# A change to a kernel

A Trainium2 kernel in raw Bass. Each change is traced through the code before it is run; then its result is given, and at the end why.

## The inputs

From the reference program:

~~~python
kernel_name = 'mk_hybrid_d2_jaxref_r8_579e51'
~~~

The reference program's inputs, by name, type and shape:

~~~text
L0_attn_a_x: float32 [2, 1024, 128]
L0_attn_a_W_in: float32 [128, 512]
L0_attn_a_conv_w: float32 [256, 1, 4]
L0_attn_a_conv_b: float32 [256]
L0_attn_a_W_dt: float32 [256, 256]
L0_attn_a_b_dt: float32 [256]
L0_attn_a_W_B: float32 [256, 64]
L0_attn_a_W_C: float32 [256, 64]
L0_attn_a_D: float32 [256]
L0_attn_a_W_out: float32 [256, 128]
L0_attn_b_Q: float32 [128, 64]
L0_attn_b_K: float32 [128, 64]
L0_attn_b_V: float32 [128, 64]
L0_attn_b_O: float32 [128, 64]
L0_ffn_wqkv: float32 [2, 128, 1536]
L0_ffn_q_scale: float32 [2, 64]
L0_ffn_k_scale: float32 [2, 64]
L0_ffn_wo: float32 [2, 512, 128]
L0_ffn_ln_g: float32 [2, 128]
L0_ffn_ln_b: float32 [2, 128]
L0_ffn_w1: float32 [2, 128, 682]
L0_ffn_b1: float32 [2, 682]
L0_ffn_w2: float32 [2, 341, 128]
L0_ffn_b2: float32 [2, 128]
L1_attn_a_Wq: float32 [128, 128]
L1_attn_a_bq: float32 [128]
L1_attn_a_Wk: float32 [128, 128]
L1_attn_a_bk: float32 [128]
L1_attn_a_Wv: float32 [128, 128]
L1_attn_a_bv: float32 [128]
L1_attn_a_Wo: float32 [128, 128]
L1_attn_a_bo: float32 [128]
L1_attn_b_Wq: float32 [16, 128, 64]
L1_attn_b_Wk: float32 [16, 128, 64]
L1_attn_b_Wv: float32 [16, 128, 64]
L1_attn_b_Wp: float32 [1024, 128]
L1_attn_b_bp: float32 [128]
L1_attn_b_rel_table: float32 [33, 16]
L1_ffn_weights: float32 [128, 128]
L1_ffn_scale: float32 [128]
L1_ffn_bias: float32 [128]
~~~

## The kernel

This version passes the check below. Parts that the changes do not touch are left out, as marked.

~~~python
from contextlib import ExitStack
import numpy as np
import concourse.bass as bass
from concourse import mybir
from concourse.alu_op_type import AluOpType as ALU
ACT = mybir.ActivationFunctionType
F32 = mybir.dt.float32
BF16 = mybir.dt.bfloat16
AX_X = mybir.AxisListType.X
ds = bass.ds
P = 128
B, S = 2, 1024
GW = 512
NG = B * S // GW
GB = S // GW
NT = B * S // P
TB = S // P
EPS = 1e-5
# ... lines 19 to 29 left out
DEPTH, HEADS, DH, WINDOW = 2, 8, 64, 64
CH = HEADS // 2
HID = 341
HC = 3
# ... lines 34 to 38 left out
RH, RD = 16, 8
REL = 16
NEAR = P + REL
# ... lines 42 to 48 left out
def build(nc, ins, out, last=99):
    ctx = ExitStack()
    with ctx:
# ... lines 52 to 59 left out
        def sb(name, shape, dt=F32):
            return ctx.enter_context(nc.sbuf_tensor(name, shape, dt))
        def sem(name):
            return ctx.enter_context(nc.semaphore(name))
        ps = ctx.enter_context(nc.psum_tensor("ps", [P, 8, GW], F32))
        bank = [ps[:, i, :] for i in range(8)]
        parts = nc.dram_tensor("parts", (6, B * P, S), BF16, kind="Internal").ap()
        bias_rows = nc.dram_tensor("bias_rows", (16, P + NEAR), F32, kind="Internal").ap()
        xT = sb("xT", [P, B, S])
        nT = sb("nT", [P, B, S])
# ... lines 70 to 75 left out
        cols = sb("cols", [P, 4])
# ... lines 77 to 79 left out
        def gate(eng, extra=0):
# ... lines 81 to 84 left out
        def group(t, g):
            return t[:, g // GB, (g % GB) * GW:(g % GB + 1) * GW]
# ... lines 87 to 130 left out
                        .then_inc(self.rstd_ready, 1)
        ln_x = Layernorm("ln", xT, nT)
# ... lines 133 to 140 stand in the diff
            sp.dma_start(identb[:, :], ins["identb"]).then_inc(const_loaded, 16)
            sp.dma_start(meanw[:, :], ins["meanw"]).then_inc(const_loaded, 16)
            sp.dma_start(headw[:, :], ins["headw"]).then_inc(const_loaded, 16)
        def load_pe(pe):
            pe.wait_ge(const_loaded, 64)
            pe.wait_ge(in_loaded, 16)
            for t in range(NT):
                mm = pe.transpose(bank[t // 4][:, (t % 4) * P:(t % 4 + 1) * P], xin[:, t, :], ident[:, :])
                if t % 4 == 3:
                    mm.then_inc(xpose_ready, 1)
# ... lines 151 to 164 stand in the diff
            ("xct", [P, HALVES, B, P]), ("uu", [P, B, INNER]), ("ee", [P, B, INNER]),
            ("dtt", [P, B, INNER]), ("dtx", [P, B, INNER]), ("bcs", [P, B, P]), ("bct", [P, 2 * B, P]),
# ... lines 167 to 169 left out
        w_dbc = wm[:, WM_DBC:WM_OUT].rearrange("p (h n) -> p h n", h=HALVES)
        w_out = wm[:, WM_OUT:WM_V].rearrange("p (h n) -> p h n", h=HALVES)
# ... lines 172 to 183 stand in the diff
        NY = NL + 3
        class Mamba:
            def sp(self, sp):
                for dst, src in ((wm[:, :], ins["wm"]), (qmat[:, :, :], ins["qmat"]), (gmask[:, :, :], ins["gmask"]),
                                 (bdt[:, :], ins["b_dt"].partition_broadcast(P))):
                    sp.dma_start(dst, src).then_inc(mw_loaded, 16)
            def pe(self, pe):
# ... lines 191 to 203 left out
                with pe.Fori(0, TB) as c:
                    pe.wait_ge(xct_ready, HALVES * (c + 1))
                    pe.wait_ge(h_done, 2 * c)
# ... lines 207 to 317 left out
            def dve(self, v):
# ... lines 319 to 333 left out
                with v.Fori(0, TB) as c:
# ... lines 335 to 356 left out
                    for i in range(1, NY - 1):
                        v.wait_ge(y_ready, NY * c + i + 1)
                        v.wait_ge(e_ready, NQ * c + i)
                        if i == 1:
                            v.wait_ge(y_used, (NY - 1) * c + 1)
                        v.tensor_tensor(tv[:, i % 3, :, :], ev[:, (i - 1) % 3, :, :],
                                        bank[i % 3][:, :].rearrange("p (b i) -> p b i", b=B), ALU.mult).then_inc(y_used, 1)
                        v.wait_ge(y_used, (NY - 1) * c + i + 1)
                        v.wait_ge(acc_done, (NY - 2) * c + i - 1)
                        v.tensor_tensor(ya[:, :, :], ya[:, :, :], tv[:, i % 3, :, :], ALU.add).then_inc(acc_done, 1)
                    v.wait_ge(e_ready, NQ * c + NQ)
                    v.tensor_tensor(hst[0:STATE, :, :], hst[0:STATE, :, :], ev[0:STATE, (NQ - 1) % 3, :, :], ALU.mult)\
                        .then_inc(h_done, 1)
                    v.wait_ge(h_done, 2 * c + 1)
                    v.wait_ge(y_ready, NY * c + NY)
                    v.tensor_tensor(hst[0:STATE, :, :], hst[0:STATE, :, :],
                                    bank[(NY - 1) % 3][0:STATE, :].rearrange("p (b i) -> p b i", b=B), ALU.add)\
                        .then_inc(h_done, 1)
                    v.wait_ge(h_done, 2 * c + 2)
                    v.wait_ge(yt_ready, c + 1)
                    for h in range(HALVES):
                        v.scalar_tensor_tensor(tv[:, h, :, 0:P], xc[:, h, :, ds(c * P, P)], conv_v[:, h, 5:6],
                                               bank[3][:, h * B * P:(h + 1) * B * P].rearrange("p (b t) -> p b t", b=B),
                                               ALU.mult, ALU.add).then_inc(out_done, 1)
                        v.wait_ge(out_done, 4 * c + 2 * h + 1)
                        v.tensor_tensor(zs[:, h, :, ds(c * P, P)], zs[:, h, :, ds(c * P, P)], tv[:, h, :, 0:P], ALU.mult)\
# ... lines 383 to 389 stand in the diff
            ("vc", [P, NT, 2, P]), ("qm", [P, 2, B * S]), ("kk", [P, B, S]), ("oT", [P, CH, B * S]),
            ("pt", [P, 3, 2, BAND]), ("rd", [P, 2, GW]), ("ab", [P, 2, 4, GW]), ("cq", [P, 2, 2, GW]),
            ("rv", [P, 2, 2, GW]), ("gl", [P, HC, GW]), ("uh", [P, HC, GW]), ("maskb", [P, 2, BAND], BF16))
# ... lines 393 to 399 left out
        class Transformer:
            def __init__(self, name):
# ... lines 402 to 404 left out
                self.preset = sem(name + "_preset")
                self.shifted = sem(name + "_shifted")
                self.wc_ready = sem(name + "_wc_ready")
                self.proj_ready = sem(name + "_proj_ready")
# ... lines 409 to 415 left out
                self.v_ready = sem(name + "_v_ready")
                self.v_copied = sem(name + "_v_copied")
                self.sim_ready = sem(name + "_sim_ready")
                self.exp_done = sem(name + "_exp_done")
                self.pv_ready = sem(name + "_pv_ready")
                self.rd_done = sem(name + "_rd_done")
                self.o_done = sem(name + "_o_done")
# ... lines 423 to 425 left out
                self.gelu_done = sem(name + "_gelu_done")
# ... lines 427 to 433 stand in the diff
                with sp.Fori(k * DEPTH, (k + 1) * DEPTH) as l:
# ... lines 435 to 437 left out
            def pool(self, p, k):
                p.memset(qm[DH:P, 0, :], 0.0).then_inc(self.preset, 1)
                p.memset(qm[0:DH, 1, :], 0.0).then_inc(self.preset, 1)
                p.wait_ge(self.preset, 5 * k + 2)
                p.memset(vc[:, :, :, :], 1.0).then_inc(self.preset, 1)
                p.wait_ge(self.preset, 5 * k + 3)
                for b in range(B):
                    p.memset(hT[DH:P, b, 0:1], 0.0).then_inc(self.preset, 1)
                p.wait_ge(self.preset, 5 * k + 5)
                with p.Fori(k * DEPTH, (k + 1) * DEPTH) as l:
                    with p.Fori(0, CH) as c:
                        n = l * CH + c
                        p.wait_ge(self.wl_loaded, 16 * l + 16)
                        p.wait_ge(self.v_ready, 4 * n)
                        p.tensor_copy(wc[:, :, :], wl_qkv[:, :, ds(c * P, P)]).then_inc(self.wc_ready, 1)
# ... lines 453 to 460 left out
            def pe(self, pe, k):
# ... lines 462 to 464 left out
                with pe.Fori(k * DEPTH, (k + 1) * DEPTH) as l:
                    with pe.Fori(0, CH) as c:
# ... lines 467 to 469 left out
                        def project(g):
                            if g == 0:
                                pe.wait_ge(self.exp_done, 16 * n)
                            for j, (w, bk) in enumerate(((1, 1), (0, 0), (3, 3), (2, 2))):
                                if g == 0 and j == 2:
                                    pe.wait_ge(self.o_done, 8 * n)
                                if g > 0:
                                    pe.wait_ge(self.ab_done, 16 * n + 4 * (g - 1) + j + 1)
                                pe.matmul(bank[bk][:, :], wc[:, w, :], group(hT, g), start=True, stop=True)\
                                    .then_inc(self.proj_ready, 1)
                        def values(g):
                            pe.wait_ge(self.v_copied, 4 * n + (g - 1 if g >= 2 else 0))
                            for t in range(4 * g, 4 * g + 4):
                                b, t0 = t // TB, (t % TB) * P
                                mm = pe.matmul(bank[6 + g % 2][:, (t % 4) * P:(t % 4 + 1) * P],
                                               hT[:, b, t0:t0 + P], wc[:, 4, :], start=True, stop=True)
                            mm.then_inc(self.v_ready, 1)
# ... lines 487 to 505 left out
                        def attend(t):
# ... lines 507 to 516 left out
                            for h in range(2):
                                first = min(w, GW - j * P)
                                mm = pe.matmul(bank[2 + 2 * h + g % 2][:, j * P:j * P + first], vc[:, t, h, :],
                                               pt[:, t % 3, h, 0:first], start=t % TB == 0, stop=j == 3,
                                               skip_group_check=True)
                                if spill:
                                    mm = pe.matmul(bank[2 + 2 * h + (g + 1) % 2][:, 0:w - first], vc[:, t, h, :],
                                                   pt[:, t % 3, h, first:w], start=True, stop=False,
                                                   skip_group_check=True)
# ... lines 526 to 571 left out
            def act(self, a, k):
                ln_x.act(a, 1 + 2 * k)
                with a.Fori(k * DEPTH, (k + 1) * DEPTH) as l:
                    with a.Fori(0, CH) as c:
# ... lines 576 to 590 left out
                        def values(g):
                            a.wait_ge(self.v_ready, 4 * n + g + 1)
                            v4 = vc[:, 4 * g:4 * g + 4, :, :].rearrange("p t h (x d) -> p t (h x) d", d=DH)
                            a.activation(v4[:, :, 0:4:3, :],
                                         bank[6 + g % 2][:, :].rearrange("p (t h d) -> p t h d", t=4, h=2),
                                         ACT.Copy).then_inc(self.v_copied, 1)
# ... lines 597 to 624 left out
                    for g in range(NG):
                        for j in range(HC):
                            a.wait_ge(self.hid_ready, 2 * HC * (NG * l + g) + j + 1)
                            a.wait_ge(self.u_done, HC * (NG * l + g - 1) + j + 1 if g else HC * NG * l)
                            a.activation(gl[:, j, :], bank[3 + j][:, :], ACT.Gelu,
                                         bias=vec[:, V_B1 + HC + j:V_B1 + HC + j + 1]).then_inc(self.gelu_done, 1)
# ... lines 631 to 633 left out
            def dve(self, v, k):
# ... lines 635 to 641 left out
                with v.Fori(k * DEPTH, (k + 1) * DEPTH) as l:
                    v.wait_ge(self.wl_loaded, 16 * l + 16)
                    shift()
                    with v.Fori(0, CH) as c:
# ... lines 646 to 672 left out
                        for g in range(NG):
                            v.wait_ge(self.pv_ready, 16 * n + 4 * g + 4)
                            for h in range(2):
                                num, bk = slice(h * DH, (h + 1) * DH), bank[2 + 2 * h + g % 2]
                                v.wait_ge(self.rd_done, 12 * n + 3 * g + 3)
                                v.tensor_tensor(oT[num, ds(c, 1), g * GW:(g + 1) * GW].rearrange("p a t -> p (a t)"),
                                                bk[num, :], rd[num, g % 2, :], ALU.mult).then_inc(self.o_done, 1)
                    for g in range(NG):
                        v.wait_ge(self.wo_ready, NG * l + g + 1)
                        v.tensor_tensor(group(nT, g), group(nT, g), bank[g][:, :], ALU.add).then_inc(self.wo_added, 1)
# ... lines 683 to 686 left out
                    for g in range(NG):
                        for j in range(HC):
# ... lines 689 to 691 left out
                            v.scalar_tensor_tensor(uh[:, j, :], bank[j][:, :], vec[:, V_B1 + j:V_B1 + j + 1],
                                                   gl[:, j, :], ALU.add, ALU.mult).then_inc(self.u_done, 1)
                        v.wait_ge(self.out_ready, NG * l + g + 1)
                        v.scalar_tensor_tensor(group(nT, g), bank[6 + g % 2][:, :], vec[:, V_B2:V_B2 + 1],
# ... lines 696 to 702 stand in the diff
            eng.wait_ge(stage_done, 4 * l + 4 * (g.n + 1))
        def end_layers(eng):
            gates[eng.engine].n += DEPTH
# ... lines 706 to 724 stand in the diff
                self.bmf = None if not bias else self.oT[:, 0:2, :].rearrange("p a t -> p (a t)")[
                    :, 0:2 * npairs * NEAR].rearrange("p (h q) -> p h q", q=NEAR)
                self.call = LN_CALLS[name]
                self.before = 1 if bias else 0
                self.loaded = sem(name + "_loaded")
                self.tab_loaded = sem(name + "_tab_loaded") if bias else None
                self.vrow_set = sem(name + "_vrow_set") if bias else None
                self.vrow_stored = sem(name + "_vrow_stored") if bias else None
                self.bmf_loaded = sem(name + "_bmf_loaded") if bias else None
                self.preset = sem(name + "_preset")
# ... lines 735 to 741 stand in the diff
                self.v_copied = per_pass["v_copied"]
                self.max_done = sem(name + "_max_done")
                self.row_ready = sem(name + "_row_ready")
# ... lines 745 to 758 stand in the diff
                    for h in range(self.nh):
                        for half in range(GB):
                            for j in range(4 * (half + 1)):
                                out.append((unit, b, h, half, j, max(j * P, half * GW), (half + 1) * GW))
                            unit += 1
                return out
            def loop(self, eng):
                return eng.Fori(0, self.np) if self.np > 1 else ExitStack()
            def sp(self, sp):
                name = self.name
                for dst, src in ((self.w[:, :, :], "w"), (self.wp[:, :, :], "wp"), (self.bp[:, :], "bp")):
                    sp.dma_start(dst, ins[name + "_" + src]).then_inc(self.loaded, 16)
                sp.dma_start(self.cmask[:, :, :], ins["cmask"]).then_inc(self.loaded, 16)
                if self.bias:
                    sp.dma_start(self.tab[:, :], ins[name + "_tab"]).then_inc(self.tab_loaded, 16)
                    sp.wait_ge(self.vrow_set, 3)
                    sp.dma_start(bias_rows, self.vrow[:, :]).then_inc(self.vrow_stored, 16)
                    sp.wait_ge(self.vrow_stored, 16)
                    for h in range(2 * self.np):
                        src = bass.AP(bias_rows.tensor, h * (P + NEAR), [[1, P], [1, NEAR]])
                        sp.dma_start(self.bmf[:, h, :], src).then_inc(self.bmf_loaded, 16)
                with self.loop(sp) as c:
# ... lines 781 to 824 stand in the diff
                with self.loop(pe) as c:
                    n = 0 if self.np == 1 else c
                    m = n + self.before
# ... lines 828 to 853 stand in the diff
                        w = (i + 1) * P
                        for a in range(0, w, GW):
                            e = min(w, a + GW)
                            pe.matmul(bank[2 * (r % 3) + a // GW][:, 0:e - a], q, self.kb[:, b * S + a:b * S + e],
                                      start=True, stop=e < w, skip_group_check=True)
# ... lines 859 to 874 stand in the diff
                        mm = pe.matmul(bank[4 + unit % 4][:, q0 - half * GW:q1 - half * GW],
                                       self.vc[:, b * TB + j, h, :], self.pt[:, s % 4, 0:q1 - q0],
                                       start=j == 0, stop=j == 4 * (half + 1) - 1, skip_group_check=True)
                        mm.then_inc(self.pv_ready, 1)
                    for s, (unit, b, h, half, j, q0, q1) in enumerate(steps):
# ... lines 880 to 892 stand in the diff
                                    mm = pe.matmul(o[:, lo - q0:hi - q0], self.cmask[:, 2, :],
                                                   self.bmc[:, part, h, lo - j * P:hi - j * P], start=False,
                                                   stop=part == 1, skip_group_check=True)
# ... lines 896 to 902 left out
                pe.wait_ge(self.o_done, units * self.np)
                pe.wait_ge(self.exp_done, ns * self.np)
                for g in range(NG):
                    for c in range(self.np):
                        mm = pe.matmul(bank[g], self.wp[:, c, :], self.oT[:, c, g * GW:(g + 1) * GW],
                                       start=c == 0, stop=c == self.np - 1)
# ... lines 909 to 940 stand in the diff
                        a.wait_ge(self.pv_ready, ns * n + last[unit] + 1)
                        a.wait_ge(self.o_done, units * n + max(unit - 1, 0))
                        a.activation(self.rd[num, unit % 2, :], bank[4 + unit % 4][den, :], ACT.Ln)\
                            .then_inc(self.rd_done, 1)
                        a.wait_ge(self.rd_done, 2 * (units * n + unit) + 1)
# ... lines 946 to 948 left out
                    for s, (unit, b, h, half, j, q0, q1) in enumerate(steps):
                        a.wait_ge(self.score_ready, ns * n + s + 1)
                        a.wait_ge(self.pv_ready, ns * n + max(s - 3, 0))
                        a.activation(self.pt[:, s % 4, 0:q1 - q0], bank[s % 4][:, 0:q1 - q0], ACT.Exp,
                                     scale=self.scale).then_inc(self.exp_done, 1)
# ... lines 954 to 958 left out
            def dve(self, v):
                nh, steps = self.nh, self.steps()
                units, ns, nr = B * nh * GB, len(self.steps()), B * nh * TB
                last = {}
                for s, st in enumerate(steps):
                    last[st[0]] = s
                ln_x.dve(v, self.call)
                v.wait_ge(self.loaded, 64)
                if self.bias:
                    v.wait_ge(self.tab_loaded, 16)
                    v.wait_ge(self.vrow_set, 1)
                    v.tensor_scalar(self.vrow[:, P - 1:P - 1 + REL], self.tab[:, 0:REL], self.tab[:, REL:REL + 1],
                                    1.0 / self.scale, ALU.subtract, ALU.mult).then_inc(self.vrow_set, 1)
                    v.wait_ge(self.bmf_loaded, 16 * 2 * self.np)
                    v.tensor_copy(self.bm[:, 0, :, :], self.bmf[:, :, :]).then_inc(self.bm_ready, 1)
                    v.wait_ge(self.bm_ready, 1)
                    v.tensor_tensor(self.bm[:, 1, :, :], self.bmf[:, :, :], self.bm[:, 0, :, :], ALU.subtract)\
                        .then_inc(self.bm_ready, 1)
                    v.wait_ge(self.bm_ready, 2)
                with self.loop(v) as c:
                    n = 0 if self.np == 1 else c
                    m = n + self.before
# ... lines 981 to 986 stand in the diff
                        v.tensor_reduce(self.mx[:, r:r + 1], ps[:, 2 * (r % 3):2 * (r % 3) + 2, :]
                                        .rearrange("p a b -> p (a b)")[:, 0:(i + 1) * P], AX_X, ALU.max)\
                            .then_inc(self.max_done, 1)
# ... lines 990 to 995 stand in the diff
                        v.wait_ge(self.rd_done, 2 * (units * n + unit) + 2)
                        dst = self.oT[num, ds(c, 1) if self.np > 1 else slice(0, 1), (b * GB + half) * GW:(b * GB + half + 1) * GW]
                        v.tensor_tensor(dst.rearrange("p a t -> p (a t)"), bank[4 + unit % 4][num, :],
                                        self.rd[num, unit % 2, :], ALU.mult).then_inc(self.o_done, 1)
# ... lines 1000 to 1013 stand in the diff
                sp.dma_start(self.w[:, :], ins["sl_w"]).then_inc(self.loaded, 16)
                sp.dma_start(self.vec[:, :], ins["sl_v"]).then_inc(self.loaded, 16)
            def pe(self, pe, k):
# ... lines 1017 to 1019 left out
                for g in range(NG):
                    pe.matmul(bank[g], self.w[:, :], group(nT, g), start=True, stop=True).then_inc(self.ready, 1)
# ... lines 1022 to 1025 left out
            def dve(self, v, k):
# ... lines 1027 to 1029 left out
                v.tensor_scalar(self.w[:, :], self.w[:, :], -1.0, None, ALU.add).then_inc(self.signed, 1)
                ln_x.dve(v, self.call(k))
                for g in range(NG):
                    v.wait_ge(self.ready, NG * k + g + 1)
                    v.tensor_scalar(self.t[:, g, :], bank[g], self.vec[:, 0:1], self.vec[:, 1:2], ALU.mult, ALU.add)\
                        .then_inc(self.scaled, 1)
                    v.wait_ge(self.scaled, NG * k + g + 1)
# ... lines 1037 to 1043 stand in the diff
        class Rope:
            NU = B * RH // 4
            NS = GB * TB
# ... lines 1047 to 1133 left out
            def pool(self, p):
# ... lines 1135 to 1150 left out
                def values(u, par):
                    p.wait_ge(self.v_ready, B * TB)
                    p.tensor_copy(self.vc[:, par, :, :, 0:8], self.vall[:, ds(u, 1), :, :]
                                  .rearrange("p a j (h d) -> p (a j) h d", d=8)).then_inc(self.vc_ready, 1)
# ... lines 1155 to 1162 left out
            def pe(self, pe):
# ... lines 1164 to 1181 left out
                def row(u, par, k):
                    h, i, half = k // (TB * GB), k // GB % TB, k % GB
                    if k == 0:
                        pe.wait_ge(self.unit_loaded[par], 8 * 13 * (u - par + 2))
                    pe.wait_ge(self.max_done, self.NROW * u + max(k - 1, 0))
                    pe.matmul(bank[4 + k % 2], self.qs[:, par, h, i * P:(i + 1) * P],
                              self.ks[:, par, h, half * GW:(half + 1) * GW], start=True, stop=True)\
                        .then_inc(self.row_ready, 1)
# ... lines 1190 to 1197 left out
                def step(u, par, more):
                    pe.wait_ge(self.maxima_loaded, 16 * (u + 1))
                    pe.wait_ge(self.vc_ready, u + 1)
                    def attend(s):
# ... lines 1202 to 1205 left out
                        for h in range(4):
                            mm = pe.matmul(bank[6][32 * h:32 * h + 32, :], self.vc[:, par, j, h, :],
                                           self.pt[:, (2 * s + h // 2) % 4, h % 2, :], start=j == 0, stop=j == TB - 1,
                                           skip_group_check=True)
# ... lines 1210 to 1299 left out
            def dve(self, v):
# ... lines 1301 to 1330 left out
                def rows(u, k0, k1):
# ... lines 1332 to 1384 left out
        def _(sp):
# ... lines 1386 to 1398 left out
        def _(eng):
# ... lines 1400 to 1406 left out
        def _(eng):
# ... lines 1408 to 1413 left out
        def _(eng):
# ... lines 1415 to 1421 left out
        def _(eng):
# ... lines 1423 to 1465 left out
def rope_tables():
# ... lines 1467 to 1470 left out
    rows = lambda a: np.tile(np.repeat(a, 2, axis=1).T, (RH, 1))
# ... lines 1472 to 1479 left out
def pack(a):
# ... lines 1481 to 1503 left out
    bq, bk = f("L1_attn_a_bq"), f("L1_attn_a_bk")
# ... lines 1505 to 1529 left out
~~~

## The check

Each version is built for the chip and then run in the instruction-level simulator with its race detector on. The run must end, and the outputs must be finite and agree with the reference within bounds. A version can fail by a data race, a semaphore race, a deadlock, NaN or inf, wrong values, a read of memory that it has not written, or a refusal by the build. The simulator fills memory that was never written with NaN and refuses most reads of bytes that still belong to an earlier tile. The race detector takes semaphore waits and drains, with what follows from them, as order. Queue order serves between TensorE's matmuls and transposes, except in the row-tile case below; on another engine it does not order a compute instruction's write after an earlier compute instruction's read, whatever the distance. It also counts as data races, when nothing orders them, two engines on one PSUM bank and 32-partition quadrant, reads included; two matmuls from different row tiles of one tiling mode into one bank and quadrant; and two Pool instructions in which different Q7 cores both read or both write the same 16 partitions, the cores being counted from each operand's start partition. A wait on an engine's compute instruction covers its earlier compute instructions. Most reads of SBUF or PSUM bytes last written under another tensor's name are refused, padding included.

## Change 1, to the kernel above

~~~diff
--- before.py
+++ after.py
@@ -133,8 +133,7 @@
         LN_CALLS = {"mamba": 0, "t1": 1, "ca": 2, "t2": 3, "ra": 4, "s1": 5, "cm": 6, "s2": 7}
         xin, = scope(("xin", [P, NT, P]))
         in_loaded, const_loaded = sem("in_loaded"), sem("const_loaded")
-        cols_set = sem("cols_set")
-        xpose_ready, xpose_used = sem("xpose_ready"), sem("xpose_used")
+        xpose_ready = sem("xpose_ready")
         def load_sp(sp):
             sp.dma_start(ident[:, :], ins["ident"]).then_inc(const_loaded, 16)
             sp.dma_start(xin[:, :, :], ins["x"].rearrange("b (t p) f -> p (b t) f", p=P)).then_inc(in_loaded, 16)
@@ -151,14 +150,14 @@
         def load_dve(v):
             for g in range(NG):
                 v.wait_ge(xpose_ready, g + 1)
-                v.tensor_copy(group(xT, g), bank[g][:, :]).then_inc(xpose_used, 1)
+                v.tensor_copy(group(xT, g), bank[g][:, :])
         def load_act(a):
             a.preload_act_table_set(LN_EXP)
         def load_pool(p):
-            p.memset(cols[:, 0:1], EPS).then_inc(cols_set, 1)
-            p.memset(cols[:, 1:2], 2.0 ** -60).then_inc(cols_set, 1)
-            p.memset(cols[:, 3:4], 0.0).then_inc(cols_set, 1)
-            p.memset(cols[:, 2:3], 15.0 * float(np.log(2.0))).then_inc(cols_set, 1)
+            p.memset(cols[:, 0:1], EPS)
+            p.memset(cols[:, 1:2], 2.0 ** -60)
+            p.memset(cols[:, 3:4], 0.0)
+            p.memset(cols[:, 2:3], 15.0 * float(np.log(2.0)))
         (zs, xi, xc, wm, qmat, gmask, bdt, xct, uu, ee, dtt, dtx, bcs, bct, gt, gm, ev, xv, tv, hst, ya) = scope(
             ("zs", [P, HALVES, B, S]), ("xi", [P, HALVES, B, S + TAPS - 1]), ("xc", [P, HALVES, B, S]),
             ("wm", [P, WM_N]), ("qmat", [P, NL + 3, P]), ("gmask", [P, NL + 1, P]), ("bdt", [P, INNER]),
@@ -172,12 +171,12 @@
         conv_v = wm[:, WM_V:WM_N].rearrange("p (h n) -> p h n", h=HALVES)
         (mw_loaded, pads_set, in_ready, x_copied, z_copied, conv_done, silu_done, xct_ready, dbc_ready,
          u_ready, sp_done, bcs_ready, dt_ready, dtx_ready, bct_psum, bct_ready, g_psum, gt_ready, gm_ready,
-         q_ready, e_ready, x_ready, y_ready, y_used, acc_done, h_done, yt_ready, out_done, mo_ready, mo_added) = [
+         q_ready, e_ready, x_ready, y_ready, y_used, acc_done, h_done, yt_ready, out_done, mo_ready) = [
             sem("m_" + n) for n in (
                 "mw_loaded pads_set in_ready x_copied z_copied conv_done silu_done xct_ready dbc_ready "
                 "u_ready sp_done bcs_ready dt_ready dtx_ready bct_psum bct_ready g_psum gt_ready gm_ready "
                 "q_ready e_ready x_ready y_ready y_used acc_done h_done yt_ready out_done mo_ready "
-                "mo_added").split()]
+                "").split()]
         QSTEPS = [Q_IN] + list(range(NL)) + [Q_END, Q_ALL]
         NQ = len(QSTEPS)
         NX = NL + 1
@@ -383,7 +382,7 @@
                             .then_inc(out_done, 1)
                 for g in range(NG):
                     v.wait_ge(mo_ready, g + 1)
-                    v.tensor_tensor(group(xT, g), group(xT, g), bank[g][:, :], ALU.add).then_inc(mo_added, 1)
+                    v.tensor_tensor(group(xT, g), group(xT, g), bank[g][:, :], ALU.add)
         mamba = Mamba()
         (rot, wl, wc, hT, vc, qm, kk, oT, pt, rd, ab, cq, rv, gl, uh, maskb) = scope(
             ("rot", [P, 4, S]), ("wl", [P, WL_N]), ("wc", [P, 5, P]), ("hT", [P, B, S + 1]),
@@ -427,7 +426,6 @@
                 self.u_done = sem(name + "_u_done")
                 self.out_ready = sem(name + "_out_ready")
                 self.out_added = sem(name + "_out_added")
-                self.summed = sem(name + "_summed")
             def sp(self, sp, g0, k):
                 sp.dma_start(rot[:, :, :], ins["rot"]).then_inc(self.tab_loaded, 16)
                 sp.dma_start(maskb[:, :, :], ins["maskb"]).then_inc(self.tab_loaded, 16)
@@ -696,7 +694,7 @@
                                                group(nT, g), ALU.add, ALU.add).then_inc(self.out_added, 1)
                     layer_gate(v, l - k * DEPTH)
                 end_layers(v)
-                v.tensor_tensor(xT[:, :, :], xT[:, :, :], nT[:, :, :], ALU.add).then_inc(self.summed, 1)
+                v.tensor_tensor(xT[:, :, :], xT[:, :, :], nT[:, :, :], ALU.add)
         def layer_gate(eng, l):
             g = gates[eng.engine]
             eng.drain().then_inc(stage_done, 1)
@@ -706,19 +704,19 @@
         tf = Transformer("tf")
         scale7 = float(DH) ** -0.5
         per_pass = {k: sem("c_" + k) for k in (
-            "v_ready v_copied proj_ready mt_psum mt_ready mneg_loaded negm_ready half_ready").split()}
+            "v_ready v_copied proj_ready mt_psum mt_ready negm_ready").split()}
         class Causal:
             def __init__(self, name, npairs, nh, scale, bias):
                 self.name, self.np, self.nh, self.scale, self.bias = name, npairs, nh, scale, bias
                 (self.kk, self.qm, self.kb, self.qb, self.vc, self.oT, self.w, self.wc, self.wp, self.pt,
-                 self.rd, self.mneg, self.mx, self.negm, self.mt, self.cmask, self.ones, self.bm,
+                 self.rd, self.mx, self.negm, self.mt, self.cmask, self.bm,
                  self.vrow, self.tab, self.bp, self.bmc) = scope(*[(name + "_" + k[0],) + k[1:] for k in (
-                     ("kk", [P, B * S]), ("qm", [P, nh, B * S]), ("kb", [P, B * S], BF16),
+                     ("kk", [P, nh, B * S]), ("qm", [P, nh, B * S]), ("kb", [P, B * S], BF16),
                      ("qb", [P, nh, B * S], BF16), ("vc", [P, NT, 2, P]), ("oT", [P, npairs, B * S]),
                      ("w", [P, 3, npairs * P]), ("wc", [P, 3, P]), ("wp", [P, npairs, P]), ("pt", [P, 4, GW]),
-                     ("rd", [P, 2, GW]), ("mneg", [P, B * nh * TB, P], BF16), ("mx", [P, B * nh * TB]),
-                     ("negm", [P, B * nh * TB], BF16), ("mt", [P, P], BF16), ("cmask", [P, 3, P], BF16),
-                     ("ones", [P, P], BF16), ("bm", [P, 2, 2 * npairs, NEAR], BF16),
+                     ("rd", [P, 2, GW]), ("mx", [P, B * nh * TB]),
+                     ("negm", [P, B * nh * TB], BF16), ("mt", [P, P]), ("cmask", [P, 3, P], BF16),
+                     ("bm", [P, 2, 2 * npairs, NEAR], BF16),
                      ("vrow", [2 * npairs, P + NEAR]),
                      ("tab", [2 * npairs, REL + 1]), ("bp", [P, 1]),
                      ("bmc", [P, 2, 2, NEAR], BF16))])
@@ -735,7 +733,8 @@
                 self.v_ready = per_pass["v_ready"]
                 self.wc_ready = sem(name + "_wc_ready") if npairs > 1 else None
                 self.evacuated = sem(name + "_evacuated")
-                self.half_ready = per_pass["half_ready"]
+                self.half0 = sem(name + "_half0")
+                self.half1 = sem(name + "_half1")
                 self.exp_done = sem(name + "_exp_done")
                 self.o_done = sem(name + "_o_done")
                 self.proj_ready = per_pass["proj_ready"]
@@ -745,14 +744,15 @@
                 self.negm_ready = per_pass["negm_ready"]
                 self.mt_psum = per_pass["mt_psum"]
                 self.mt_ready = per_pass["mt_ready"]
-                self.mneg_loaded = per_pass["mneg_loaded"]
+                self.mneg_loaded = sem(name + "_mneg_loaded")
                 self.pv_ready = sem(name + "_pv_ready")
                 self.score_ready = sem(name + "_score_ready")
                 self.out_ready = sem(name + "_out_ready")
                 self.rd_done = sem(name + "_rd_done")
                 self.bm_ready = sem(name + "_bm_ready") if bias else None
                 self.bmc_ready = sem(name + "_bmc_ready") if bias else None
-                self.added = sem(name + "_added")
+                self.rows = [slice(h * DH, (h + 1) * DH) for h in range(nh)]
+                self.extra = [slice((1 - h) * DH, (1 - h) * DH + 1) for h in range(nh)]
             def steps(self):
                 out, unit = [], 0
                 for b in range(B):
@@ -781,44 +781,48 @@
                     n = 0 if self.np == 1 else c
                     m = n + self.before
                     sp.wait_ge(self.mt_ready, m + 1)
-                    k = B * self.nh * TB
-                    sp.dma_start(self.mneg[0:1, :, :], self.mt[0:k, :]).then_inc(self.mneg_loaded, 16)
+                    for h in range(self.nh):
+                        for b in range(B):
+                            k = (b * self.nh + h) * TB
+                            sp.dma_start(self.qm[self.extra[h], h, b * S:(b + 1) * S].rearrange("p (i t) -> (p i) t", t=P),
+                                         self.mt[k:k + TB, :]).then_inc(self.mneg_loaded, 16)
             def pool(self, p):
                 nh = self.nh
-                p.memset(self.ones[:, :], 1.0).then_inc(self.preset, 1)
-                p.memset(self.mneg[:, :, :], 0.0).then_inc(self.preset, 1)
+                for t in (self.qm, self.kk, self.qb, self.kb):
+                    p.memset(t[tuple(slice(None) for _ in t.shape)], 0.0).then_inc(self.preset, 1)
                 p.memset(self.vc[:, :, :, :], 1.0).then_inc(self.preset, 1)
-                p.wait_ge(self.preset, 3)
+                p.wait_ge(self.preset, 5)
                 if self.bias:
                     p.memset(self.vrow[:, 0:P - 1], -1e29).then_inc(self.vrow_set, 1)
                     p.wait_ge(self.vrow_set, 1)
                     p.memset(self.vrow[:, P - 1 + REL:P + NEAR], 0.0).then_inc(self.vrow_set, 1)
-                if self.nh == 2:
-                    if self.bias:
-                        p.wait_ge(self.vrow_set, 3)
-                    p.memset(self.qm[DH:P, 0, :], 0.0).then_inc(self.preset, 1)
-                    p.memset(self.qm[0:DH, 1, :], 0.0).then_inc(self.preset, 1)
-                    p.wait_ge(self.preset, 5)
-                else:
-                    p.memset(self.oT[DH:P, 0, :], 0.0).then_inc(self.preset, 1)
-                    p.wait_ge(self.preset, 4)
+                    p.wait_ge(self.vrow_set, 2)
+                for h in range(nh):
+                    p.memset(self.kk[self.extra[h], h, :], 1.0).then_inc(self.preset, 1)
+                    p.wait_ge(self.preset, 6 + h)
+                if nh == 1:
+                    p.memset(self.oT[:, :, :], 0.0).then_inc(self.preset, 1)
                 with self.loop(p) as c:
                     n = 0 if self.np == 1 else c
                     m = n + self.before
-                    ne = NG * (self.nh + 1)
                     p.wait_ge(self.v_ready, 4 * m)
                     if self.np > 1:
                         p.wait_ge(self.loaded, 64)
                         p.tensor_copy(self.wc[:, :, :], self.w[:, :, ds(c * P, P)]).then_inc(self.wc_ready, 1)
-                    for b in range(B):
-                        p.wait_ge(self.evacuated, ne * n + (b + 1) * ne // B)
-                        cols_ = slice(b * S, (b + 1) * S)
-                        p.tensor_tensor(self.qb[:, :, cols_], self.qm[:, :, cols_],
-                                        cols[:, 3:4].unsqueeze(2).to_broadcast([P, nh, S]), ALU.add).then_inc(self.half_ready, 1)
-                        p.tensor_copy(self.kb[:, cols_], self.kk[:, cols_]).then_inc(self.half_ready, 1)
+                    for g in range(GB, NG):
+                        p.wait_ge(self.evacuated, 2 * nh * (NG * n + g + 1))
+                        for h in range(nh):
+                            r, cols_ = self.rows[h], slice(g * GW, (g + 1) * GW)
+                            if h:
+                                p.wait_ge(self.half1, 2 * nh * (GB * n + g - GB) + 2 * h)
+                            elif g > GB:
+                                p.wait_ge(self.half1, 2 * nh * (GB * n + g - GB))
+                            zero = cols[r, 3:4].to_broadcast([DH, GW])
+                            p.tensor_tensor(self.qb[r, h, cols_], self.qm[r, h, cols_], zero, ALU.add).then_inc(self.half1, 1)
+                            p.tensor_tensor(self.kb[r, cols_], self.kk[r, h, cols_], zero, ALU.add).then_inc(self.half1, 1)
             def pe(self, pe):
                 nh, steps = self.nh, self.steps()
-                units, ns, nr, ne = B * nh * GB, len(self.steps()), B * nh * TB, NG * (self.nh + 1)
+                units, ns, nr, ne = B * nh * GB, len(self.steps()), B * nh * TB, 2 * NG * self.nh
                 ln_x.pe(pe, self.call)
                 pe.wait_ge(self.loaded, 64)
                 pe.wait_ge(ln_x.normed, NG * (self.call + 1))
@@ -828,26 +832,19 @@
                     wc = self.wc if self.np > 1 else self.w
                     if self.np > 1:
                         pe.wait_ge(self.wc_ready, n + 1)
-                    for g in range(NG):
-                        if g >= 2:
-                            pe.wait_ge(self.evacuated, ne * n + (nh + 1) * (g - 1))
-                        elif g == 0:
-                            pe.wait_ge(self.exp_done, ns * n)
-                            pe.wait_ge(self.o_done, units * n)
-                        for k in range(2):
-                            pe.matmul(bank[2 * (g % 2) + k], wc[:, k, :], group(nT, g), start=True, stop=True)\
-                                .then_inc(self.proj_ready, 1)
-                        pe.wait_ge(self.v_copied, 4 * m + (g - 1 if g >= 2 else 0))
+                    def project(g, k, bk):
+                        pe.matmul(bank[bk], wc[:, k, :], group(nT, g), start=True, stop=True)\
+                            .then_inc(self.proj_ready, 1)
+                    def values(g, bk):
                         for t in range(4 * g, 4 * g + 4):
-                            mm = pe.matmul(bank[6 + g % 2][:, (t % 4) * P:(t % 4 + 1) * P],
+                            mm = pe.matmul(bank[bk][:, (t % 4) * P:(t % 4 + 1) * P],
                                            nT[:, t // TB, (t % TB) * P:(t % TB + 1) * P], wc[:, 2, :],
                                            start=True, stop=True)
                         mm.then_inc(self.v_ready, 1)
-                    pe.wait_ge(self.evacuated, ne * (n + 1))
-                    for r in range(nr):
+                    def row(r):
                         b, h, i = r // (nh * TB), r // TB % nh, r % TB
-                        if h == 0 and i == 0:
-                            pe.wait_ge(self.half_ready, 4 * m + 2 * (b + 1))
+                        if h == 0 and i % 4 == 0:
+                            pe.wait_ge((self.half0, self.half1)[b], 2 * nh * (GB * n + i // 4 + 1))
                         if r >= 3:
                             pe.wait_ge(self.max_done, nr * n + r - 2)
                         q = self.qb[:, h, b * S + i * P:b * S + (i + 1) * P]
@@ -859,16 +856,42 @@
                         o = (w - P) % GW
                         pe.matmul(bank[2 * (r % 3) + (w - P) // GW][:, o:o + P], identb[:, :], self.cmask[:, 0, :],
                                   start=False, stop=True, skip_group_check=True).then_inc(self.row_ready, 1)
-                    pe.wait_ge(self.v_copied, 4 * m + 4)
+                    pe.wait_ge(self.exp_done, ns * n)
+                    for g in range(GB):
+                        for k in range(2):
+                            project(g, k, 2 * g + k)
+                    pe.wait_ge(self.o_done, units * n)
+                    values(0, 6)
+                    values(1, 7)
+                    for r in range(nr):
+                        if r == 2:
+                            pe.wait_ge(self.v_copied, 4 * m + 1)
+                            project(2, 0, 6)
+                        if r == 4:
+                            pe.wait_ge(self.v_copied, 4 * m + 2)
+                            project(2, 1, 7)
+                        if r == 5:
+                            pe.wait_ge(self.evacuated, ne * n + 5 * nh)
+                            project(3, 0, 6)
+                        if r == 6:
+                            pe.wait_ge(self.evacuated, ne * n + 6 * nh)
+                            project(3, 1, 7)
+                        if r == nr // 2:
+                            pe.wait_ge(self.evacuated, ne * n + 8 * nh)
+                            values(2, 6)
+                        row(r)
                     pe.wait_ge(self.negm_ready, m + 1)
                     pe.transpose(bank[7][0:nr, 0:P // 2].bitcast(BF16), self.negm[:, :], identb[:, :])\
                         .then_inc(self.mt_psum, 1)
-                    pe.wait_ge(self.mneg_loaded, 16 * m + 16)
+                    values(3, 5)
+                    pe.wait_ge(self.preset, 5 + nh)
+                    pe.wait_ge(self.mneg_loaded, 16 * B * nh * (n + 1))
                     if self.bias:
                         pe.wait_ge(self.bmc_ready, n + 1)
                     def attend(s):
                         unit, b, h, half, j, q0, q1 = steps[s]
                         pe.wait_ge(self.exp_done, ns * n + s + 1)
+                        pe.wait_ge(self.v_copied, 4 * m + 4)
                         if j == 0:
                             pe.wait_ge(self.o_done, units * n + max(unit - 3, 0))
                             pe.wait_ge(self.mt_ready, m + 1)
@@ -880,13 +903,10 @@
                         if s >= 4:
                             pe.wait_ge(self.exp_done, ns * n + s - 3)
                         o = bank[s % 4]
-                        pe.matmul(o[:, 0:q1 - q0], self.kk[:, b * S + j * P:b * S + (j + 1) * P],
-                                  self.qm[:, h, b * S + q0:b * S + q1], start=True, stop=False, skip_group_check=True)
-                        mm = pe.matmul(o[:, 0:q1 - q0], self.ones[:, :],
-                                       self.mneg[:, (b * nh + h) * TB + q0 // P:(b * nh + h) * TB + q1 // P, :],
-                                       start=False, stop=q0 >= j * P + NEAR,
+                        lo, hi = max(q0, j * P), min(q1, j * P + (NEAR if self.bias else P))
+                        mm = pe.matmul(o[:, 0:q1 - q0], self.kk[:, h, b * S + j * P:b * S + (j + 1) * P],
+                                       self.qm[:, h, b * S + q0:b * S + q1], start=True, stop=lo >= hi,
                                        skip_group_check=True)
-                        lo, hi = max(q0, j * P), min(q1, j * P + (NEAR if self.bias else P))
                         if lo < hi:
                             if self.bias:
                                 for part in range(2):
@@ -909,32 +929,42 @@
                     mm.then_inc(self.out_ready, 1)
             def act(self, a):
                 nh, steps = self.nh, self.steps()
-                units, ns, nr, ne = B * nh * GB, len(self.steps()), B * nh * TB, NG * (self.nh + 1)
+                units, ns, nr, ne = B * nh * GB, len(self.steps()), B * nh * TB, 2 * NG * self.nh
                 last = {}
                 for s, st in enumerate(steps):
                     last[st[0]] = s
                 ln_x.act(a, self.call)
-                a.wait_ge(self.preset, 5 if nh == 2 else 4)
+                a.wait_ge(self.preset, 2)
                 with self.loop(a) as c:
                     n = 0 if self.np == 1 else c
                     m = n + self.before
-                    for g in range(NG):
+                    def evacuate(g):
                         cols_ = slice(g * GW, (g + 1) * GW)
-                        a.wait_ge(self.proj_ready, 2 * (NG * m + g) + 1)
-                        a.wait_ge(self.half_ready, 4 * m)
-                        for h in range(nh):
-                            r = slice(h * DH, (h + 1) * DH) if nh == 2 else slice(0, P)
-                            a.activation(self.qm[r, h, cols_], bank[2 * (g % 2)][r, :], ACT.Copy)\
-                                .then_inc(self.evacuated, 1)
-                        a.wait_ge(self.proj_ready, 2 * (NG * m + g) + 2)
-                        a.activation(self.kk[:, cols_], bank[2 * (g % 2) + 1], ACT.Copy).then_inc(self.evacuated, 1)
+                        a.wait_ge((self.half0, self.half1)[g // GB], 2 * nh * GB * n)
+                        for k, dst in enumerate((self.qm, self.kk)):
+                            a.wait_ge(self.proj_ready, 2 * (NG * m + g) + 1 + k)
+                            for h in range(nh):
+                                bk = 2 * g + k if g < GB else 6 + k
+                                a.activation(dst[self.rows[h], h, cols_], bank[bk][self.rows[h], :], ACT.Copy)\
+                                    .then_inc(self.evacuated, 1)
+                    def values(g, bk):
                         a.wait_ge(self.v_ready, NG * m + g + 1)
                         v4 = self.vc[:, 4 * g:4 * g + 4, :, :].rearrange("p t h (x d) -> p t (h x) d", d=DH)
-                        a.activation(v4[:, :, 0:4:3, :], bank[6 + g % 2].rearrange("p (t h d) -> p t h d", t=4, h=2),
+                        a.activation(v4[:, :, 0:4:3, :], bank[bk].rearrange("p (t h d) -> p t h d", t=4, h=2),
                                      ACT.Copy).then_inc(self.v_copied, 1)
+                    for g in range(GB):
+                        evacuate(g)
+                    a.wait_ge(self.preset, 5)
+                    for g in range(GB):
+                        values(g, 6 + g)
+                    for g in range(GB, NG):
+                        evacuate(g)
+                    values(2, 6)
                     a.wait_ge(self.mt_psum, m + 1)
+                    a.wait_ge(self.mneg_loaded, 16 * B * nh * n)
                     a.activation(self.mt[0:nr, :], bank[7][0:nr, 0:P // 2].bitcast(BF16), ACT.Copy)\
                         .then_inc(self.mt_ready, 1)
+                    values(3, 5)
                     def inverse(unit):
                         h = unit // GB % nh
                         num, den = slice(h * DH, (h + 1) * DH), slice((1 - h) * DH, (2 - h) * DH)
@@ -981,6 +1011,13 @@
                     if self.bias:
                         v.wait_ge(self.score_ready, ns * n)
                         v.tensor_copy(self.bmc[:, :, :, :], self.bm[:, :, ds(2 * c, 2), :]).then_inc(self.bmc_ready, 1)
+                    v.wait_ge(self.preset, 5)
+                    for g in range(GB):
+                        v.wait_ge(self.evacuated, 2 * nh * (NG * n + g + 1))
+                        for h in range(nh):
+                            r, cols_ = self.rows[h], slice(g * GW, (g + 1) * GW)
+                            v.tensor_copy(self.qb[r, h, cols_], self.qm[r, h, cols_]).then_inc(self.half0, 1)
+                            v.tensor_copy(self.kb[r, cols_], self.kk[r, h, cols_]).then_inc(self.half0, 1)
                     for r in range(nr):
                         i = r % TB
                         v.wait_ge(self.row_ready, nr * n + r + 1)
@@ -990,6 +1027,8 @@
                     v.wait_ge(self.max_done, nr * (n + 1))
                     v.wait_ge(self.mt_psum, m)
                     v.tensor_scalar(self.negm[:, :], self.mx[:, :], -1.0, None, ALU.mult).then_inc(self.negm_ready, 1)
+                    if nh == 1:
+                        v.wait_ge(self.preset, 7)
                     for unit in range(units):
                         b, h, half = unit // (nh * GB), unit // GB % nh, unit % GB
                         num = slice(h * DH, (h + 1) * DH)
@@ -1000,14 +1039,14 @@
                 for g in range(NG):
                     v.wait_ge(self.out_ready, g + 1)
                     v.scalar_tensor_tensor(group(xT, g), bank[g], self.bp[:, 0:1], group(xT, g),
-                                           ALU.add, ALU.add).then_inc(self.added, 1)
+                                           ALU.add, ALU.add)
         class SignLinear:
             def __init__(self, name):
                 self.w, self.vec, self.t = scope((name + "_w", [P, P]), (name + "_vec", [P, 2]),
                                                  (name + "_t", [P, NG, GW]))
                 self.loaded, self.signed = sem(name + "_loaded"), sem(name + "_signed")
                 self.ready, self.scaled = sem(name + "_ready"), sem(name + "_scaled")
-                self.clipped, self.added = sem(name + "_clipped"), sem(name + "_added")
+                self.clipped = sem(name + "_clipped")
             def call(self, k):
                 return 5 + 2 * k
             def sp(self, sp, k):
@@ -1037,7 +1076,7 @@
                     v.tensor_scalar(self.t[:, g, :], self.t[:, g, :], MAX_VAL, -MAX_VAL, ALU.min, ALU.max)\
                         .then_inc(self.clipped, 1)
                     v.wait_ge(self.clipped, NG * k + g + 1)
-                    v.tensor_tensor(group(xT, g), group(xT, g), self.t[:, g, :], ALU.add).then_inc(self.added, 1)
+                    v.tensor_tensor(group(xT, g), group(xT, g), self.t[:, g, :], ALU.add)
         single = Causal("ca", 1, 1, 1.0, False)
         multi = Causal("cm", 8, 2, scale7, True)
         linear = SignLinear("sl")
~~~

### Trace

1. Hunks in diff order.
 - Load: `cols_set` and `xpose_used` go. The xT copies and four `cols` memsets lose their increments.
 - Mamba: `mo_added` goes.
 - Transformer: `summed` goes.
 - `per_pass`: loses `mneg_loaded` and `half_ready`.
 - Causal tensors: `kk` becomes [P, nh, B*S], `mt` becomes F32, `mneg` and `ones` go. New `half0`, `half1`, `rows`, `extra`, and a `mneg_loaded` per name.
 - SP: B*nh DMAs write `mt` rows into `qm[self.extra[h], h, ...]`.
 - Pool: five presets, ones rows in `kk`, vrow wait 2, second-half casts under `half1`.
 - PE: projections of groups 0 and 1 go to banks 0-3, values to 6, 7, 6, 5, and groups 2 and 3 are interleaved with the rows. Scores use one matmul over the extended `kk`/`qm`.
 - ACT: `evacuate(g)` and `values(g, bk)`.
 - DVE: first-half casts under `half0`, preset 7 wait for nh=1, `added` goes.
 - SignLinear: `added` goes.

2. Does a removed increment orphan a wait? `cols_set`, `xpose_used` and `mo_added` are deleted names, and the printed code holds no wait on them. The name list still gives 29 names for 29 targets, because `"mo_ready " ""` splits cleanly. `layer_gate` shows the style of the stage borders, `eng.drain().then_inc(stage_done, 1)`; the body of `gate` is left out. Nothing printed fails here.

3. Space. For nh=2, `kk` adds 2048*4 = 8192 bytes. `mneg` gave back 32*128*2 = 8192, `ones` 256, and `mt` takes 256 more. The net is 0. For nh=1 `kk` is unchanged and `mneg` frees 4096. Growth is nil.

4. Is the folded maximum right? For h=0 the head rows are 0..63 and the extra row is 64. `kk[64,0,:]` is 1.0 and `qm[64,0,:]` receives the negated maxima. For h=1 they are rows 64..127 and row 0. The casts copy only `self.rows[h]`, so `qb` keeps zero in its other rows. The arithmetic replaces the old ones matmul, given 64-wide heads; `num` for h=0 is 0:64.

5. Presets. Pool increments in order: qm 1, kk 2, qb 3, kb 4, vc 5, ones rows from 6. ACT waits 2 before writing qm and kk, and 5 before vc. DVE waits 5 before qb and kb. PE waits 5+nh before scores. For nh=1 the oT memset makes 7, and DVE waits 7. All of these counts match.

6. SP DMA. It waits `mt_ready` m+1, and that follows the PE transpose, which follows `exp_done` ns*n, so earlier score reads of qm are finished. The completion counts are 16*B*nh per pass, matching PE's wait. The view `"p (i t) -> (p i) t"` merges a one-partition dim with a free dim. How the builder lowers that is not printed, so it stays open.

7. PE bank use in "ca": nh=1, n=0, nr=16, ne=8. The first block is `project(g, k, 2 * g + k)`: g=0 writes banks 0 and 1, g=1 writes banks 2 and 3. Then values(0) writes bank 6 and values(1) bank 7. ACT drains them by `bk = 2 * g + k if g < GB else 6 + k`: `evacuated` 1 (bank 0), 2 (bank 1), 3 (bank 2), 4 (bank 3).

8. First rows. Row r writes `bank[2 * (r % 3) + a // GW]`. Row 0 has w=128 and writes bank 0. Its wait is `half0` >= 2*1*(0+0+1) = 2. DVE makes half0=2 after `evacuated` >= 2, so banks 0 and 1 have been read by ACT. Row 0 is closed.

9. Row 1: i=1, w=128, bank 2*(1%3) = 2. Does any wait place ACT's read of bank 2 (evacuated 3) before it? `if h == 0 and i % 4 == 0` is false for i=1. `if r >= 3` is false. The inserts at `r == 2`, `r == 4` and so on come later. The last PE waits before it are `exp_done` 0, `o_done` 0 and `half0` 2. Of the `evacuated` counts, that half0 value depends only on 2. So `pe.matmul(bank[2]...)` for row 1 has no order after `a.activation(self.qm[...], bank[2][...])` of evacuate(1). The replaced code had `pe.wait_ge(self.evacuated, ne * (n + 1))` ahead of all rows, and that line is removed.

10. Could an indirect path serve? DVE casts group 0 before it waits `evacuated` 4, so half0=2 does not imply group 1. ACT reaches evacuate(1) straight after evacuate(0), while DVE casts group 0, so in time ACT may often finish first, but nothing enforces it. The Trainium skill's PSUM page says bank and quadrant must be guarded by semaphore and that simultaneous access collides. The detector asks for an order and finds none, both for the bytes (columns 0..127 of bank 2) and for the bank.

11. Later rows. Row 2 writes bank 4, which is free, and waits `v_copied` 1 first; ACT issues values(0) after evacuate(1), so from there on banks 2 and 3 are covered. Row 4 in bank 2 is therefore safe. project(2,0,6) follows v_copied 1, project(2,1,7) follows v_copied 2, project(3,0,6) follows evacuated 5, and project(3,1,7) follows evacuated 6. values(2,6) at r=8 waits evacuated 8. values(3,5) follows negm_ready, after all maxima. Only row 1 is exposed.

12. "cm" repeats the same hole: row 1 waits half0 >= 4 for n=0, reached after evacuated 4, while bank 2 is read by evacuations 5 and 6.

13. The vrow change in "cm". Pool's first memset gives 1. Then Pool's second memset and DVE's `tensor_scalar` (gated on >= 1) both increment. `p.wait_ge(self.vrow_set, 2)` can be met by either one. The old wait was 3, which needed both. This is a semaphore race, but it lies in the later bias stage.

14. Weighing. The unordered bank 2 access between PE row 1 and ACT's evacuation occurs in "ca", LN call 2, before "cm", call 6, and holds on every schedule as missing order. The vrow ambiguity comes second, and the DMA view is an open builder risk. The forecast is a data race on PSUM bank 2.

Verdict before the run: it fails with a data race (chance of passing: 4 in 100).

### Result

The version was refused by the build.

~~~text
AssertionError: Cannot rearrange SBTensorHandle or PSumTensorHandle across different partitions
  line 1567, in kernel: build(nc, ins, out)
  line 1423, in build: @block.sync
  line 1434, in _: stage.sp(sp, *call)
  line 787, in sp: sp.dma_start(self.qm[self.extra[h], h, b * S:(b + 1) * S].rearrange("p (i t) -> (p i) t", t=P),
~~~

## Trying a fix

Line 787 of the message is the store into `self.qm[self.extra[h], h, ...]`. Its slice has one partition and S = 1024 elements, and `"p (i t) -> (p i) t"` asks for TB = 8 rows of 128 in dim 0, merging partition and free dims, which the build refuses for SBUF. Change 1 brought the line in; step 6 left it open. The repair must keep dim 0 at one partition; this one splits only the free part: [1, 8, 128] against `self.mt[k:k+TB, :]`, the form the old `mneg[0:1, :, :]` store used. The refusal also hid two missing orders named in steps 9 and 13. Row 1 needs `evacuated` ne*n + 4*nh before bank 2, and Pool's wait is raised to all three `vrow_set` increments, because 2 can be met by either of two unordered ones.

~~~diff
--- before.py
+++ after.py
@@ -785,5 +785,5 @@
                         for b in range(B):
                             k = (b * self.nh + h) * TB
-                            sp.dma_start(self.qm[self.extra[h], h, b * S:(b + 1) * S].rearrange("p (i t) -> (p i) t", t=P),
+                            sp.dma_start(self.qm[self.extra[h], h, b * S:(b + 1) * S].rearrange("p (i t) -> p i t", t=P),
                                          self.mt[k:k + TB, :]).then_inc(self.mneg_loaded, 16)
             def pool(self, p):
@@ -797,5 +797,5 @@
                     p.wait_ge(self.vrow_set, 1)
                     p.memset(self.vrow[:, P - 1 + REL:P + NEAR], 0.0).then_inc(self.vrow_set, 1)
-                    p.wait_ge(self.vrow_set, 2)
+                    p.wait_ge(self.vrow_set, 3)
                 for h in range(nh):
                     p.memset(self.kk[self.extra[h], h, :], 1.0).then_inc(self.preset, 1)
@@ -865,4 +865,6 @@
                     values(1, 7)
                     for r in range(nr):
+                        if r == 1:
+                            pe.wait_ge(self.evacuated, ne * n + 4 * nh)
                         if r == 2:
                             pe.wait_ge(self.v_copied, 4 * m + 1)
~~~

The view keeps one partition and has the layout of the store it replaces. ACT reaches 4*nh from projections issued before any row, so the new PE wait cannot close a cycle. DVE's `vrow_set` increment needs only Pool's first one, so 3 is reachable. No space or semaphore is added. The remaining risk is that only SP's block was reached: the other engines' left-out lines and the longer interleaving have not yet been built or raced. Chance of passing: 77 in 100.

The patched version passed the check.

The run confirms that the build takes the new view and that the three edits together pass, though not on a chip; no edit was tested alone. The view cures the refusal for the check. For row 1, "needs `evacuated` ne*n + 4*nh" is too much: 3*nh covers bank 2. "needs only Pool's first one" leaves out `loaded`, `tab_loaded` and the `ln_x.dve` call before them. Waiting for 3 holds Pool behind DVE; dropping that wait is an untested alternative.

## Why change 1 failed

The deciding rule is the builder's: in a rearrange of an SBTensorHandle or PSumTensorHandle the partition axis may not be grouped with a free one, even at size 1. The Trainium skill's SBUF page gives the background: partitions come from dim 0 alone. The old `mneg` store kept that axis apart. Bank 2 needs a wait that covers ACT's read, once given by the wait ahead of all rows; a count reachable through unordered increments orders neither, which the old wait for all of them avoided.

On a chip. The build refuses this version, so no program exists and nothing reaches a chip.

The trace in hindsight. Step 6 found the line and stopped: "How the builder lowers that is not printed, so it stays open." Step 14 then ranked it below the race. The string alone shows `p` grouped with a free axis, while the other printed rearranges of SBUF and PSUM tensors keep `p` by itself, such as `"p a b -> p (a b)"`. A build refusal comes before any race can be seen.

The race of steps 9 to 12 holds by the printed waits, but no run showed it. Step 9 gives the width wrongly, and step 10 the columns: `w = (i + 1) * P` is 256 for i=1, so row 1 writes columns 0..255 of bank 2, which is the same bank. The patched version closes it with `pe.wait_ge(self.evacuated, ne * n + 4 * nh)` at `r == 1`. The ambiguous `vrow_set` wait of step 13 is also real by the code, and no run showed it; in the patched version Pool waits for 3, which takes all three increments.

To carry over. When a change adds a rearranged view of an SBUF or PSUM tensor, check that the rearrange does not group the partition axis with a free one, even when its size is 1, and settle this before ranking races.
